# Rescheduling the mean-bias matmuls and bias sums of the later batches on the tensor and vector engines

A Trainium2 kernel in raw Bass, reviewed for correctness before it was run.

## The reference

~~~python
import numpy as np
import jax
import jax.numpy as jnp
def _softmax(x, axis=-1):
    return jax.nn.softmax(x, axis=axis)
def _gelu(x):
    return jax.nn.gelu(x, approximate=True)
def _silu(x):
    return jax.nn.silu(x)
def _sigmoid(x):
    return jax.nn.sigmoid(x)
def _layernorm(x, axis=-1, eps=1e-05):
    m = jnp.mean(x, axis=axis, keepdims=True)
    v = jnp.var(x, axis=axis, keepdims=True)
    return (x - m) / jnp.sqrt(v + eps)
def _scatter_add(tgt, idx, src, axis=0):
    return tgt.at[idx].add(src)
def _segment_sum(src, seg, n):
    return jax.ops.segment_sum(src, seg, n)
kernel_name = 'mk_cond_resid_d1_seqx_r2_4806c4'
def setup_inputs(seed: int=0):
    np.random.seed(seed)
    _w = jnp.asarray
    def _rec_inputs():
        import jax
        import jax.numpy as jnp
        _rk = jax.random.key(seed)
        x = 0.000341 + 1 * jax.random.normal(jax.random.fold_in(_rk, 1), (4, 1024, 512), jnp.float32)
        _lenS = 1024 - jax.random.randint(jax.random.fold_in(_rk, 7), (4,), 0, max(1, 1024 // 4) + 1, jnp.int32)
        _lenS2 = 1024 - jax.random.randint(jax.random.fold_in(_rk, 8), (4,), 0, max(1, 1024 // 4) + 1, jnp.int32)
        cond_512 = -0.003599 + 1.01223 * jax.random.normal(jax.random.fold_in(_rk, 11), (4, 256), jnp.float32)
        return (x, cond_512)
    x, cond_512 = _rec_inputs()
    def _L0_cond_setup():
        import jax, jax.numpy as jnp
        import numpy as np
        B, L, D = (8, 1024, 512)
        key = jax.random.key(seed)
        k0, k1, k2, k3 = jax.random.split(key, 4)
        hidden0 = jax.random.normal(k0, (B, D // 2), dtype=jnp.float32)
        hidden1 = jax.random.normal(k1, (B, D // 2), dtype=jnp.float32)
        x = jax.random.normal(k2, (B, L, D), dtype=jnp.float32)
        W = jax.random.normal(k3, (3 * D, D), dtype=jnp.float32) * (1.0 / np.sqrt(3 * D))
        b = jnp.zeros((D,), dtype=jnp.float32)
        return {'hidden0': hidden0, 'hidden1': hidden1, 'x': x, 'W': W, 'b': b}
    _L0_cond_all = _L0_cond_setup()
    _L0_cond_in = {k: v for k, v in _L0_cond_all.items() if k in ('W', 'b')}
    del _L0_cond_all
    return {'x': x, 'cond_512': cond_512, 'L0_cond_W': _L0_cond_in['W'], 'L0_cond_b': _L0_cond_in['b']}
def reference(x, cond_512, L0_cond_W, L0_cond_b):
    import jax
    import jax.numpy as jnp
    def _L0_cond_ref(hidden0, hidden1, x, W, b):
        import jax, jax.numpy as jnp
        import numpy as np
        B, L, D = (8, 1024, 512)
        hidden = jnp.concatenate([hidden0, hidden1], axis=-1)
        x_mean = jnp.mean(x, axis=1, keepdims=True)
        ones_L = jnp.ones((1, L, 1), dtype=x.dtype)
        fused = jnp.concatenate([x, x_mean * ones_L, hidden[:, None, :] * ones_L], axis=-1)
        relation = jax.nn.relu(jnp.einsum('bld,do->blo', fused, W) + b)
        return relation
    x = x + _L0_cond_ref(cond_512, cond_512, x, L0_cond_W, L0_cond_b)
    return x
_drawn_inputs = setup_inputs
def setup_inputs(seed=0):
    import zlib
    import numpy as np
    out = dict(_drawn_inputs(seed))
    spreads = {'L0_cond_b': (0.0, 0.1)}
    factors = {}
    for name, (base, spread) in spreads.items():
        noise = np.random.default_rng([zlib.crc32(name.encode()), seed]).standard_normal(out[name].shape)
        drawn = base * np.exp(spread * noise) if base else spread * noise
        out[name] = jnp.asarray(drawn.astype(out[name].dtype))
    for name, factor in factors.items():
        out[name] = (out[name] * factor).astype(out[name].dtype)
    return out
~~~

## The kernel before

This version passed the check below.

~~~python
from contextlib import ExitStack
import concourse.bass as bass
from concourse import mybir
F32 = mybir.dt.float32
F32R = mybir.dt.float32r
BF16 = mybir.dt.bfloat16
ALU = mybir.AluOpType
ACT = mybir.ActivationFunctionType
P = 128
Q = 32
NQ = P // Q
ORDER = (0, 2, 1, 3)
LOW, HIGH = (0, 1), (2, 3)
NL = 512
HL = NL // 2
LB = NL // Q
XT_BANKS = 2
Y_BANKS = 4
SLOTS = 4
RELU_RING = 8
BACK_RING = 4
WARM = 10
def build(nc, x, cond, w, bvec, out):
    B, L, D = x.shape
    C = cond.shape[1]
    NK = D // P
    H = L // NL
    G = B * H
    CK = C // P
    LAST = G - 1
    assert D == NK * P and D == NQ * NK * Q and H == 2 and w.shape == (3 * D, D) and 2 * C == D
    assert B == 4 and NK % XT_BANKS == 0 and NK == Y_BANKS == BACK_RING and RELU_RING == H * NK
    PARTS = ((0, P), (P, P), (2 * P, 2 * P))
    FIRST = ((0, 0), (0, 1), (0, 2), (1, 0), (1, 1), (0, 3), (1, 2), (1, 3)) + tuple((2, k) for k in range(NK))
    pieces = [(0, *PARTS[part], k) for part, k in FIRST]
    pieces += [(g, 0, NL, k) for g in range(1, G) for k in range(NK)]
    def pieces_to(g):
        return 0 if isinstance(g, int) and g == 0 else NK * g + NK * (len(PARTS) - 1)
    tiles = [(g, t) for g in range(1, LAST) for t in range(NK)]
    SAVED = NK + 2
    X_FROM, X_BEHIND = 0, 3
    def has_x_step(n, shift=0):
        return 0 <= n - X_FROM - shift < NK * (G - SLOTS)
    BIAS_FROM, RELU_FROM, X0_FROM = 4, 9, 9
    xv = x.rearrange("b (h lb lm) (j e) -> (b h) j lm lb e", h=H, lm=Q, j=NQ)
    ov = out.rearrange("b (h lb lm) (j e) -> (b h) j lm lb e", h=H, lm=Q, j=NQ)
    NR = NL // P
    x_rows = x.rearrange("b (h r p) o -> (b h) p r o", h=H, p=P)
    out_rows = out.rearrange("b (h r p) o -> (b h) p r o", h=H, p=P)
    wv = w[0:2 * D, :].rearrange("(s j k m) o -> s j m k o", s=2, j=NQ, m=Q)
    w3v = w[2 * D:3 * D, :].rearrange("(r p k) o -> r p k o", r=2, k=CK)
    cv = cond.rearrange("b (j e) -> j b e", j=NQ)
    bias_line = nc.dram_tensor("bias_line", [2, D], F32).ap()
    DVE_T = NK // 2
    W1_COUNT = [16 * 2] + [16] * (NK - 1)
    def by_tile(rows):
        return rows.rearrange("p (j t m) -> p t j m", j=NQ, t=NK)
    def as_tiles(rows):
        return rows.rearrange("p t (j m) -> p t j m", j=NQ)
    with ExitStack() as ctx:
        def sb(name, shape, dt=F32):
            return ctx.enter_context(nc.sbuf_tensor(name, shape, dt))
        def psum(name, shape):
            return ctx.enter_context(nc.psum_tensor(name, shape, F32))
        def sem(name):
            return ctx.enter_context(nc.semaphore(name))
        xa = sb("xa", [P, G, LB, P])
        w1 = sb("w1", [P, NK, D])
        w2 = sb("w2", [P, NK, D])
        w3 = sb("w3", [P, 2, CK, D])
        w2x = sb("w2x", [P, 2, D])
        ones = sb("ones", [P, Q])
        w1h = sb("w1h", [P, NK, NK, P], F32R)
        w1l = sb("w1l", [P, NK, NK, P], F32R)
        xh = sb("xh", [P, SLOTS, NK, NL], F32R)
        xl = sb("xl", [P, SLOTS, NK, NL], F32R)
        relu_t = sb("relu_t", [P, RELU_RING, NL])
        back = sb("back", [P, BACK_RING, LB, Q])
        cond_c = sb("cond_c", [P, Q, CK])
        cond_t = sb("cond_t", [P, CK, Q])
        b_row = sb("b_row", [P, P])
        xsum = sb("xsum", [P, G + len(PARTS) - 1, NK])
        bsum = sb("bsum", [P, NK])
        last_bias = sb("last_bias", [P, D])
        two_rows = sb("two_rows", [P, P])
        two_rows_r = sb("two_rows_r", [P, P], F32R)
        last_hl = sb("last_hl", [P, D // 2], F32R)
        const_row = sb("const_row", [P, P])
        bias_row = sb("bias_row", [P, 2, P])
        bias = sb("bias", [P, B, NK, Q])
        warm = sb("warm", [P, NL], BF16)
        act_warm = sb("act_warm", [P, 1])
        ps_xt = psum("ps_xt", [P, XT_BANKS, NL])
        ps_y = psum("ps_y", [P, Y_BANKS, NL])
        ps_const = psum("ps_const", [P, NL])
        ps_mean = psum("ps_mean", [P, NL])
        x0_landed = [sem(f"x0_landed{h}") for h in range(len(PARTS))]
        x_landed = [sem(f"x_landed{g}") for g in range(G)]
        w1_landed = [sem(f"w1_landed{k}") for k in range(NK)]
        w2_landed, w3_landed = sem("w2_landed"), sem("w3_landed")
        cond_landed, b_landed = sem("cond_landed"), sem("b_landed")
        stored = sem("stored")
        warm_zeroed, cond_zeroed, ones_set = sem("warm_zeroed"), sem("cond_zeroed"), sem("ones_set")
        w1h_ready, w1h_rest_ready, w1l_ready = sem("w1h_ready"), sem("w1h_rest_ready"), sem("w1l_ready")
        cond_spread, const_summed, const_ready = sem("cond_spread"), sem("const_summed"), sem("const_ready")
        parts_summed, bsum_ready = sem("parts_summed"), sem("bsum_ready")
        w2x_step = sem("w2x_step")
        mean_done, bias_summed, bias_ready = sem("mean_done"), sem("bias_summed"), sem("bias_ready")
        xt_ready, xh_ready, xl_ready = sem("xt_ready"), sem("xh_ready"), sem("xl_ready")
        y_ready, y_free, relu_done = sem("y_ready"), sem("y_free"), sem("relu_done")
        turned_back, added = sem("turned_back"), sem("added")
        last_x_landed = sem("last_x_landed")
        bias_stored, last_bias_landed = sem("bias_stored"), sem("last_bias_landed")
        first_x_landed, first_biased = sem("first_x_landed"), sem("first_biased")
        first_relu_done, first_added = sem("first_relu_done"), sem("first_added")
        last_biased, last_added = sem("last_biased"), sem("last_added")
        rows_zeroed, rows_set, rows_ready = sem("rows_zeroed"), sem("rows_set"), sem("rows_ready")
        last_hi_ready, last_hl_ready = sem("last_hi_ready"), sem("last_hl_ready")
        def load_x0(eng, part, quadrants):
            l, nl = PARTS[part]
            lbs = slice(l // Q, (l + nl) // Q)
            for j in quadrants:
                eng.dma_start(xa[Q * j:Q * j + Q, 0, lbs], xv[0, j, :, lbs]).then_inc(x0_landed[part], 16)
        def load_x(eng, g, quadrants):
            for j in quadrants:
                eng.dma_start(xa[Q * j:Q * j + Q, g], xv[g, j]).then_inc(x_landed[g], 16)
        def load_w1(eng, k, first, end):
            eng.dma_start(w1[Q * first:Q * end, k], wv[0, first:end, :, k]).then_inc(w1_landed[k], 16)
        def load_w2(eng, k):
            eng.dma_start(w2[:, k], wv[1, :, :, k]).then_inc(w2_landed, 16)
        first_y = w1
        first_x = xa[:, 0].rearrange("p lb e -> p (lb e)").rearrange("p (r o) -> p r o", r=NR)
        last_x = w3[:].rearrange("p r k o -> p (r k) o")
        def store_last(eng, r, cols, added_steps):
            eng.wait_ge(last_added, added_steps)
            eng.dma_start(out_rows[LAST, :, r, cols], last_x[:, r, cols]).then_inc(stored, 16)
        def mean_bank(b):
            return (ps_mean, ps_const)[b % 2]
        block = ctx.enter_context(nc.Block())
        @block.sync
        def _(sp):
            load_x0(sp, 0, LOW)
            load_w1(sp, 0, 0, NQ // 2)
            load_x0(sp, 1, LOW)
            for k in range(1, NK):
                load_w1(sp, k, 0, NQ)
            load_x0(sp, 2, ORDER)
            load_x(sp, 1, ORDER)
            sp.wait_ge(cond_zeroed, 1)
            for j in range(NQ):
                sp.dma_start(cond_c[Q * j:Q * j + B], cv[j].rearrange("b (m k) -> b m k", k=CK)).then_inc(cond_landed, 16)
            load_x(sp, 2, ORDER)
            for k in range(NK):
                load_w2(sp, k)
            for j in range(NQ):
                sp.dma_start(b_row[Q * j:Q * j + Q], bvec[P * j:P * j + P].partition_broadcast(Q)).then_inc(b_landed, 16)
            load_x(sp, 3, ORDER)
            for r in range(2):
                sp.dma_start(w3[:, r], w3v[r]).then_inc(w3_landed, 16)
            load_x(sp, 4, ORDER)
            load_x(sp, 5, ORDER)
            sp.wait_ge(bias_summed, 1)
            for j in range(NQ):
                sp.dma_start(bias_line[0, P * j:P * j + P], bias_row[Q * j, 0]).then_inc(bias_stored, 16)
            load_x(sp, 6, ORDER)
            sp.wait_ge(bias_stored, 16 * NQ)
            sp.dma_start(last_bias[:], bias_line[0].partition_broadcast(P)).then_inc(last_bias_landed, 16)
            load_x(sp, 7, ORDER)
            sp.wait_ge(xt_ready, pieces_to(1))
            for r in range(NR):
                sp.dma_start(first_x[:, r], x_rows[0, :, r]).then_inc(first_x_landed, 16)
            sp.wait_ge(const_summed, 1)
            for r in range(NR):
                sp.dma_start(last_x[:, r], x_rows[LAST, :, r]).then_inc(last_x_landed, 16)
            for g in range(1, LAST):
                if g == LAST - 2:
                    sp.wait_ge(bias_summed, B)
                    for j in range(NQ):
                        sp.dma_start(bias_line[1, P * j:P * j + P], bias_row[Q * j + B - 1, 1]).then_inc(bias_stored, 16)
                    sp.wait_ge(bias_stored, 16 * 2 * NQ)
                    sp.wait_ge(first_biased, NR)
                    sp.dma_start(last_bias[:], bias_line[1].partition_broadcast(P)).then_inc(last_bias_landed, 16)
                sp.wait_ge(added, NK * g)
                for j in ORDER:
                    sp.dma_start(ov[g, j], xa[Q * j:Q * j + Q, g]).then_inc(stored, 16)
                if g == LAST - 4:
                    for r in range(NR):
                        sp.wait_ge(first_added, r + 1)
                        sp.dma_start(out_rows[0, :, r], first_x[:, r]).then_inc(stored, 16)
            for r in range(NR - 1):
                store_last(sp, r, slice(0, D), r + 1)
            store_last(sp, NR - 1, slice(D // 2, D), NR + 1)
            sp.wait_ge(stored, 16 * (NR + NQ * (LAST - 1) + NR + 1))
        @block.gpsimd
        def _(pool):
            nc.gpsimd.memset(cond_c[:], 0.0).then_inc(cond_zeroed, 1)
            for k in range(NK):
                pool.wait_ge(w1h_ready, k + 1)
                pool.wait_ge(w1h_rest_ready, k + 1)
                nc.gpsimd.tensor_tensor(as_tiles(w1l[:, k]), by_tile(w1[:, k]), as_tiles(w1h[:, k]),
                                        ALU.subtract).then_inc(w1l_ready, 1)
            def residual(g, t, n):
                pool.wait_ge(turned_back, n)
                rows = xa[:, g, :, Q * t:Q * t + Q]
                nc.gpsimd.tensor_tensor(rows, rows, back[:, t], ALU.add).then_inc(added, 1)
            for n, (g, t) in enumerate(tiles):
                residual(g, t, n + 1)
                r = n - BIAS_FROM
                if 0 <= r < NR:
                    pool.wait_ge(y_free, r + 1)
                    pool.wait_ge(last_bias_landed, 16)
                    nc.gpsimd.tensor_tensor(first_y[:, r], first_y[:, r], last_bias[:], ALU.add).then_inc(first_biased, 1)
                r = n - X0_FROM
                if 0 <= r < NR:
                    pool.wait_ge(first_relu_done, r + 1)
                    pool.wait_ge(first_x_landed, 16 * NR)
                    nc.gpsimd.tensor_tensor(first_x[:, r], first_x[:, r], first_y[:, r], ALU.add).then_inc(first_added, 1)
        @block.scalar
        def _(act):
            load_x0(act, 0, HIGH)
            act.wait_ge(ones_set, 1)
            nc.scalar.activation(act_warm[:], ones[:, 0:1], ACT.Relu)
            load_w1(act, 0, NQ // 2, NQ)
            load_x0(act, 1, HIGH)
            def w1_high(k):
                act.wait_ge(w1_landed[k], W1_COUNT[k])
                nc.scalar.activation(as_tiles(w1h[:, k])[:, 0:DVE_T], by_tile(w1[:, k])[:, 0:DVE_T], ACT.Copy).then_inc(w1h_ready, 1)
            def x_high(n):
                g, l, nl, k = pieces[n]
                part = g + len(PARTS) - 1 if g else min(l // P, len(PARTS) - 1)
                act.wait_ge(xt_ready, n + 1)
                nc.scalar.activation(xh[:, g % SLOTS, k, l:l + nl], ps_xt[:, n % XT_BANKS, 0:nl], ACT.Copy,
                                     accum_out=xsum[:, part, k:k + 1]).then_inc(xh_ready, 1)
            def save_first(r):
                act.wait_ge(y_ready, r + 1)
                act.wait_ge(w1l_ready, r + 1)
                nc.scalar.activation(first_y[:, r].rearrange("p (j t m) -> p t j m", j=NQ, t=NK),
                                     ps_y[:, r].rearrange("p (t j m) -> p t j m", t=NK, j=NQ), ACT.Copy).then_inc(y_free, 1)
            def save(n):
                act.wait_ge(y_ready, NK + n + 1)
                nc.scalar.activation(relu_t[:, n], ps_y[:, tiles[n][1]], ACT.Copy).then_inc(y_free, 1)
            def relu(n):
                g, t = tiles[n]
                products, slot = ps_y[:, t], n % RELU_RING
                if n < SAVED:
                    act.wait_ge(y_free, NK + n + 1)
                    products = relu_t[:, slot]
                else:
                    act.wait_ge(y_ready, NK + n + 1)
                    if n >= RELU_RING:
                        act.wait_ge(turned_back, n + 1 - RELU_RING)
                if n == 0 or (g % H == 0 and t == 0):
                    act.wait_ge(bias_ready, g // H + 1)
                nc.scalar.activation(relu_t[:, slot], products, ACT.Relu,
                                     bias=bias[:, g // H, t, g // H:g // H + 1]).then_inc(relu_done if n < SAVED else y_free, 1)
            x_high(0)
            w1_high(0)
            for n in range(1, 5):
                x_high(n)
            w1_high(1)
            x_high(5)
            x_high(6)
            w1_high(2)
            x_high(7)
            w1_high(3)
            x_high(8)
            x_high(9)
            save_first(0)
            x_high(10)
            save_first(1)
            x_high(11)
            n_x = pieces_to(1)
            x_high(n_x)
            x_high(n_x + 1)
            save_first(2)
            save_first(3)
            x_high(n_x + 2)
            x_high(n_x + 3)
            n_x = pieces_to(H)
            x_high(n_x)
            x_high(n_x + 1)
            save(0)
            save(1)
            x_high(n_x + 2)
            x_high(n_x + 3)
            save(2)
            save(3)
            n_x = pieces_to(H + 1)
            x_high(n_x)
            x_high(n_x + 1)
            save(4)
            x_high(n_x + 2)
            x_high(n_x + 3)
            save(5)
            n_x = pieces_to(SLOTS)
            assert SAVED == 6
            for n in range(len(tiles)):
                relu(n)
                if has_x_step(n, X_BEHIND - X_FROM):
                    x_high(n_x)
                    n_x += 1
                r = n - RELU_FROM
                if 0 <= r < NR:
                    act.wait_ge(first_biased, r + 1)
                    nc.scalar.activation(first_y[:, r], first_y[:, r], ACT.Relu).then_inc(first_relu_done, 1)
            act.wait_ge(rows_set, 2)
            nc.scalar.activation(two_rows_r[:], two_rows[:], ACT.Copy).then_inc(rows_ready, 1)
            act.wait_ge(last_bias_landed, 16 * 2)
            nc.scalar.activation(last_hl[:], last_bias[:, D // 2:D], ACT.Copy).then_inc(last_hi_ready, 1)
            store_last(act, NR - 1, slice(0, D // 2), NR)
        @block.vector
        def _(dve):
            def turn_x(n):
                g, l, nl, k = pieces[n]
                if k == 0:
                    if g == 0:
                        dve.wait_ge(x0_landed[min(l // P, len(PARTS) - 1)], 16 * NQ)
                    else:
                        dve.wait_ge(x_landed[g], 16 * NQ)
                if n >= XT_BANKS:
                    dve.wait_ge(xl_ready, n + 1 - XT_BANKS)
                nc.vector.transpose(ps_xt[:, n % XT_BANKS, 0:nl],
                                    xa[:, g, l // Q:(l + nl) // Q, Q * k:Q * k + Q]).then_inc(xt_ready, 1)
            def x_low(n):
                g, l, nl, k = pieces[n]
                dve.wait_ge(xh_ready, n + 1)
                nc.vector.tensor_tensor(xl[:, g % SLOTS, k, l:l + nl], ps_xt[:, n % XT_BANKS, 0:nl],
                                        xh[:, g % SLOTS, k, l:l + nl], ALU.subtract).then_inc(xl_ready, 1)
            def turn_back(n):
                if n < SAVED:
                    dve.wait_ge(relu_done, n + 1)
                else:
                    dve.wait_ge(y_free, NK + n + 1)
                if n >= BACK_RING:
                    dve.wait_ge(added, n + 1 - BACK_RING)
                nc.vector.transpose(back[:, n % BACK_RING], relu_t[:, n % RELU_RING].rearrange("p (lb om) -> p lb om", om=Q)
                                    ).then_inc(turned_back, 1)
            def mean_terms(b):
                if b == 0:
                    for part in range(1, len(PARTS)):
                        if part > 1:
                            dve.wait_ge(parts_summed, part - 1)
                        nc.vector.tensor_tensor(xsum[:, part], xsum[:, part - 1], xsum[:, part], ALU.add).then_inc(parts_summed, 1)
                    dve.wait_ge(w2_landed, 16 * NK)
                    dve.wait_ge(parts_summed, len(PARTS) - 1)
                else:
                    dve.wait_ge(w2x_step, NK * b)
                    if b > 1:
                        dve.wait_ge(mean_done, b - 1)
                total = w2x[:, b % 2]
                first = H * b + len(PARTS) - 1
                nc.vector.tensor_tensor(bsum[:], xsum[:, first], xsum[:, first + 1], ALU.add).then_inc(bsum_ready, 1)
                dve.wait_ge(bsum_ready, b + 1)
                nc.vector.tensor_scalar(total, w2[:, 0], bsum[:, 0:1], None, ALU.mult).then_inc(w2x_step, 1)
                for k in range(1, NK):
                    dve.wait_ge(w2x_step, NK * b + k)
                    nc.vector.scalar_tensor_tensor(out=total, in0=w2[:, k], scalar=bsum[:, k:k + 1], in1=total,
                                                   op0=ALU.mult, op1=ALU.add).then_inc(w2x_step, 1)
            def last_rows(step, r, y, cols):
                biased = relu_t[:, r, cols]
                dve.wait_ge(y_ready, NK * LAST + step)
                nc.vector.tensor_tensor(biased, y, last_bias[:, cols], ALU.add).then_inc(last_biased, 1)
                dve.wait_ge(last_biased, step)
                nc.vector.scalar_tensor_tensor(out=last_x[:, r, cols], in0=biased, scalar=0.0, in1=last_x[:, r, cols],
                                               op0=ALU.max, op1=ALU.add).then_inc(last_added, 1)
            def sum_bias(b):
                dve.wait_ge(mean_done, b + 1)
                row = bias_row[:, min(b, 1)]
                nc.vector.scalar_tensor_tensor(out=row, in0=mean_bank(b)[:, 0:P], scalar=1.0 / L, in1=const_row[:],
                                               op0=ALU.mult, op1=ALU.add).then_inc(bias_summed, 1)
                dve.wait_ge(bias_summed, b + 1)
                nc.vector.transpose(bias[:, b], row.rearrange("p (t b) -> p t b", b=Q)).then_inc(bias_ready, 1)
            def turn_and_split(first, end):
                for n in range(first, end):
                    early = n + 1 < end and pieces[n + 1][3] > 0
                    if early:
                        turn_x(n + 1)
                    x_low(n)
                    if n + 1 < end and not early:
                        turn_x(n + 1)
            nc.vector.memset(warm[:], 0.0).then_inc(warm_zeroed, 1)
            nc.vector.memset(ones[:], 1.0).then_inc(ones_set, 1)
            nc.vector.memset(two_rows[:], 0.0).then_inc(rows_zeroed, 1)
            dve.wait_ge(rows_zeroed, 1)
            for p in (0, P // 2):
                nc.vector.memset(two_rows[p:p + 1], 1.0).then_inc(rows_set, 1)
            def w1_rest(k):
                dve.wait_ge(w1_landed[k], W1_COUNT[k])
                nc.vector.tensor_copy(as_tiles(w1h[:, k])[:, DVE_T:NK], by_tile(w1[:, k])[:, DVE_T:NK]).then_inc(w1h_rest_ready, 1)
            turn_x(0)
            turn_x(1)
            w1_rest(0)
            x_low(0)
            turn_x(2)
            x_low(1)
            turn_x(3)
            x_low(2)
            turn_x(4)
            x_low(3)
            w1_rest(1)
            turn_x(5)
            x_low(4)
            turn_x(6)
            x_low(5)
            turn_x(7)
            w1_rest(2)
            x_low(6)
            w1_rest(3)
            x_low(7)
            turn_x(8)
            turn_and_split(8, pieces_to(1))
            turn_x(pieces_to(1))
            turn_and_split(pieces_to(1), pieces_to(H))
            dve.wait_ge(cond_landed, 16 * NQ)
            nc.vector.transpose(cond_t[:], cond_c[:].rearrange("p m k -> p k m")).then_inc(cond_spread, 1)
            turn_x(pieces_to(H))
            turn_and_split(pieces_to(H), pieces_to(H + 1))
            mean_terms(0)
            n_x = pieces_to(H + 1)
            turn_x(n_x)
            turn_and_split(n_x, n_x + NK)
            mean_terms(1)
            dve.wait_ge(const_summed, 1)
            dve.wait_ge(b_landed, 16 * NQ)
            nc.vector.tensor_tensor(const_row[:], ps_const[:, 0:P], b_row[:], ALU.add).then_inc(const_ready, 1)
            dve.wait_ge(const_ready, 1)
            sum_bias(0)
            sum_bias(1)
            n_x = pieces_to(SLOTS)
            for n in range(len(tiles)):
                if n == 2 * NK + 1:
                    sum_bias(2)
                elif n == 4 * NK + 2:
                    sum_bias(3)
                turn_back(n)
                if has_x_step(n):
                    k = (n - X_FROM) % NK
                    if k == 0:
                        turn_x(n_x)
                    if k < NK - 1:
                        turn_x(n_x + 1)
                    x_low(n_x)
                    n_x += 1
                    if pieces_to(SLOTS + H) == n_x:
                        mean_terms(2)
                    elif pieces_to(SLOTS + 2 * H) == n_x:
                        mean_terms(3)
            dve.wait_ge(last_bias_landed, 16 * 2)
            dve.wait_ge(last_x_landed, 16 * NR)
            for r in range(NR - 1):
                if r == NR - 2:
                    low = slice(P // 2, P)
                    dve.wait_ge(last_hi_ready, 1)
                    nc.vector.tensor_tensor(last_hl[low], last_bias[low, D // 2:D], last_hl[low], ALU.subtract).then_inc(last_hl_ready, 1)
                last_rows(r + 1, r, ps_y[:, r].rearrange("p (t j m) -> p j t m", t=NK, j=NQ), slice(0, D))
            last_rows(NR, NR - 1, ps_y[:, NR - 1, 0:D // 2], slice(0, D // 2))
            dve.wait_ge(y_ready, NK * LAST + NR + 1)
            rest = last_x[:, NR - 1, D // 2:D]
            nc.vector.scalar_tensor_tensor(out=rest, in0=ps_y[:, 0, 0:D // 2], scalar=0.0, in1=rest,
                                           op0=ALU.max, op1=ALU.add).then_inc(last_added, 1)
        @block.tensor
        def _(pe):
            pe.wait_ge(warm_zeroed, 1)
            for _n in range(WARM):
                nc.tensor.matmul(ps_mean[:], warm[:, 0:P], warm[:], start=True, stop=True)
            def mm(t, ls, lhs, rhs, start=False, stop=False):
                return nc.tensor.matmul(ps_y[:, t, ls], lhs, rhs, start=start, stop=stop, skip_group_check=True)
            def product(slot, k, t, ls=slice(0, NL)):
                mm(t, ls, w1h[:, k, t], xh[:, slot, k, ls], start=(k == 0))
                mm(t, ls, w1h[:, k, t], xl[:, slot, k, ls])
                return mm(t, ls, w1l[:, k, t], xh[:, slot, k, ls], stop=(k == NK - 1))
            def tile(g, slot, t):
                for k in range(NK):
                    if t == 0:
                        pe.wait_ge(xl_ready, pieces_to(g) + k + 1)
                    last = product(slot, k, t)
                last.then_inc(y_ready, 1)
            def mean_bias(b):
                if b == 1:
                    pe.wait_ge(const_ready, 1)
                elif b > 1:
                    pe.wait_ge(bias_ready, b - 1)
                pe.wait_ge(w2x_step, NK * b + NK)
                for j in range(NQ):
                    last = nc.tensor.matmul(mean_bank(b)[Q * j:Q * j + Q, 0:P], ones[:, 0:Q], w2x[:, b % 2, P * j:P * j + P], start=True, stop=True)
                last.then_inc(mean_done, 1)
            def first_rows(k, r, x, w, start=False, stop=False):
                return nc.tensor.matmul(ps_y[:, r], x[:, 0, k, P * r:P * r + P], w[:, k], start=start, stop=stop, skip_group_check=True)
            def first_low(k, stop=False):
                pe.wait_ge(w1l_ready, k + 1)
                for r in (0, 1):
                    last = first_rows(k, r, xh, w1l, stop=stop)
                    if stop:
                        last.then_inc(y_ready, 1)
            for k in range(NK):
                pe.wait_ge(w1h_ready, k + 1)
                pe.wait_ge(w1h_rest_ready, k + 1)
                for r in (0, 1):
                    piece = FIRST.index((r, k))
                    pe.wait_ge(xh_ready, piece + 1)
                    first_rows(k, r, xh, w1h, start=(k == 0))
                    pe.wait_ge(xl_ready, piece + 1)
                    first_rows(k, r, xl, w1h)
                if k == 0:
                    first_low(0)
                elif k > 1:
                    first_low(k - 1)
            first_low(NK - 1, stop=True)
            for k in range(NK):
                piece = FIRST.index((2, k))
                pe.wait_ge(xh_ready, piece + 1)
                if k == NK - 1:
                    pe.wait_ge(xl_ready, piece + 1)
                    for r in (2, 3):
                        first_rows(k, r, xh, w1h)
                        first_rows(k, r, xl, w1h)
                        first_rows(k, r, xh, w1l, stop=True).then_inc(y_ready, 1)
                    break
                for r in (2, 3):
                    first_rows(k, r, xh, w1h, start=(k == 0))
                pe.wait_ge(xl_ready, piece + 1)
                for r in (2, 3):
                    first_rows(k, r, xl, w1h)
                    first_rows(k, r, xh, w1l)
            pe.wait_ge(y_free, 2)
            for k in range(NK):
                pe.wait_ge(xl_ready, pieces_to(1) + k + 1)
                for t in (0, 1):
                    last = product(1, k, t)
                    if k == NK - 1:
                        last.then_inc(y_ready, 1)
            for t in (2, 3):
                pe.wait_ge(y_free, t + 1)
                tile(1, 1, t)
            def const_product():
                pe.wait_ge(cond_spread, 1)
                pe.wait_ge(w3_landed, 16 * 2)
                for r in range(2):
                    for k in range(CK):
                        for j in range(NQ):
                            last = nc.tensor.matmul(ps_const[Q * j:Q * j + Q, 0:P], cond_t[:, k], w3[:, r, k, P * j:P * j + P],
                                                    start=(r == 0 and k == 0), stop=(r == 1 and k == CK - 1))
                last.then_inc(const_summed, 1)
            for t in range(NK):
                pe.wait_ge(y_free, NK + t + 1)
                for k in range(NK):
                    if t == 0:
                        pe.wait_ge(xl_ready, pieces_to(H) + k + 1)
                    elif t == 2 and k == NK // 2:
                        const_product()
                        mean_bias(0)
                    elif t == 3 and k == NK // 2:
                        mean_bias(1)
                    last = product(H % SLOTS, k, t)
                last.then_inc(y_ready, 1)
            for g in range(H + 1, LAST):
                for t in range(NK):
                    pe.wait_ge(y_free, NK * (g - 1) + t + 1)
                    for k in range(NK):
                        if t == 0:
                            pe.wait_ge(xl_ready, pieces_to(g) + k + 1)
                        last = product(g % SLOTS, k, t)
                    last.then_inc(y_ready, 1)
                    if g == 2 * H and t == 2:
                        mean_bias(2)
                    elif g == 3 * H and t == 1:
                        mean_bias(3)
            def last_product(y, k, r, cols_h, cols_l, start, stop):
                rows = slice(P * r, P * r + P)
                slot = LAST % SLOTS
                nc.tensor.matmul(y, xh[:, slot, k, rows], cols_h, start=start, stop=False, skip_group_check=True)
                nc.tensor.matmul(y, xh[:, slot, k, rows], cols_l, start=False, stop=False, skip_group_check=True)
                return nc.tensor.matmul(y, xl[:, slot, k, rows], cols_h, start=False, stop=stop, skip_group_check=True)
            for r in range(NR - 1):
                pe.wait_ge(y_free, NK * (LAST - 1) + r + 1)
                for k in range(NK):
                    if r == 0:
                        pe.wait_ge(xl_ready, pieces_to(LAST) + k + 1)
                    last = last_product(ps_y[:, r], k, r, w1h[:, k], w1l[:, k], k == 0, k == NK - 1)
                last.then_inc(y_ready, 1)
            for half in range(2):
                if half == 0:
                    pe.wait_ge(y_free, NK * LAST)
                else:
                    pe.wait_ge(last_biased, 1)
                y = ps_y[:, (NR - 1) * (1 - half), 0:D // 2]
                if half == 1:
                    pe.wait_ge(rows_ready, 1)
                    pe.wait_ge(last_hl_ready, 1)
                    nc.tensor.matmul(y, two_rows_r[:], last_hl[:], start=True, stop=False, skip_group_check=True)
                for k in range(NK):
                    js = slice(half * NQ // 2, (half + 1) * NQ // 2)
                    cols_h = w1h[:, k].rearrange("p t (j m) -> p j t m", j=NQ)[:, js]
                    cols_l = w1l[:, k].rearrange("p t (j m) -> p j t m", j=NQ)[:, js]
                    last = last_product(y, k, NR - 1, cols_h, cols_l, k == 0 and half == 0, k == NK - 1)
                last.then_inc(y_ready, 1)
_INS = ['x', 'cond_512', 'L0_cond_W', 'L0_cond_b']
_OUTS = [((4, 1024, 512), 'float32')]
def kernel(**inputs):
    import numpy as _np
    import concourse.bacc as _bacc
    from concourse import mybir as _mybir
    from concourse.bass_utils import run_bass_kernel_spmd as _run
    nc = _bacc.Bacc("TRN2", target_bir_lowering=False, num_devices=1)
    arrays, args = {}, []
    for name in _INS:
        a = _np.ascontiguousarray(inputs[name])
        arrays[f"in_{name}_dram"] = a
        args.append(nc.dram_tensor(f"in_{name}_dram", a.shape, _mybir.dt.from_np(a.dtype), kind="ExternalInput").ap())
    for i, (shape, dtype) in enumerate(_OUTS):
        dt = _mybir.dt.from_np(_np.dtype(dtype))
        args.append(nc.dram_tensor(f"out_{i}_dram", shape, dt, kind="ExternalOutput").ap())
    build(nc, *args)
    r = _run(nc, [arrays], core_ids=[0])
    return r.results[0]["out_0_dram"]
~~~

## The change

The change moves the bias work of the last batch later, so that it interferes less with the steady stream of product tiles. On the vector engine `sum_bias(3)` now runs at `n == 5 * NK`, directly before the first tile that belongs to batch 3. On the tensor engine the mean product for that batch is issued after tile `t == 2` of group `3 * H`, and the dispatch inside the main tile loop becomes a single branch.

~~~diff
--- before.py
+++ after.py
@@ -429,9 +429,9 @@
             n_x = pieces_to(SLOTS)
             for n in range(len(tiles)):
                 if n == 2 * NK + 1:
                     sum_bias(2)
-                elif n == 4 * NK + 2:
+                elif n == 5 * NK:
                     sum_bias(3)
                 turn_back(n)
                 if has_x_step(n):
                     k = (n - X_FROM) % NK
@@ -560,11 +560,9 @@
                         if t == 0:
                             pe.wait_ge(xl_ready, pieces_to(g) + k + 1)
                         last = product(g % SLOTS, k, t)
                     last.then_inc(y_ready, 1)
-                    if g == 2 * H and t == 2:
-                        mean_bias(2)
-                    elif g == 3 * H and t == 1:
+                    if g == 3 * H and t == 2:
                         mean_bias(3)
             def last_product(y, k, r, cols_h, cols_l, start, stop):
                 rows = slice(P * r, P * r + P)
                 slot = LAST % SLOTS
~~~

## The check

The check is the build for the chip, then a run in the instruction-level simulator with its race detector on. The run must end, and the outputs must be finite and agree with the reference within bounds. The ways it can end:

A. it passes
B. a data race: two accesses to the same memory (SBUF, PSUM or DRAM) that nothing orders, a PSUM bank conflict among them
C. a semaphore race: a wait that different increments can meet, or an increment or clear that is not ordered with a wait and can change what the wait sees
D. deadlock or hang: instructions wait on each other for ever, whether the build finds the cycle, the simulator stops, or the run times out
E. NaN or inf turns up in an output or on the way
F. wrong values: finite, but they differ from the reference by more than the check allows
G. a read of memory that was never written or still holds another tile's data, or an access out of bounds
H. the build refuses the kernel: no space, an operand or instruction that the hardware rules do not allow, or a check of the builder such as low-precision accumulation
I. the chip stops the program with an error

## The review, before the run

Constants: B=4, NK=4, H=2, G=8, LAST=7 and SAVED=6. `tiles` holds 24 entries, with g = n//4 + 1 and t = n%4.

**`mean_done`: increments against waits (least trusted).** Only `mean_bias(b)` increments it, through `last.then_inc(mean_done, 1)`.
- The old kernel called `mean_bias` for b = 0, 1, 2 and 3.
- After the change, b = 0 and 1 are still issued inside the g = H tiles. The loop `for g in range(H + 1, LAST)` keeps only `if g == 3 * H and t == 2: mean_bias(3)`.
- No call to `mean_bias(2)` is left, so the total is 3.
- The vector engine still runs `sum_bias(2)` at `n == 2 * NK + 1` = 9 with `dve.wait_ge(mean_done, b + 1)`, which needs 3. It runs `sum_bias(3)` at n = 20, which needs 4. The second wait can never be met.

**Can `mean_bias(3)` supply the third increment in time?** It waits for `w2x_step` >= NK*3+NK = 16.
- Steps 13 to 16 come from `mean_terms(3)`, which DVE issues when `pieces_to(SLOTS + 2 * H) == n_x`, that is, at the end of trip n = 15.
- DVE is in order and is held at n = 9, so `w2x_step` stops at 12. `mean_terms(2)` at n = 7 did run, since it needs only `w2x_step` >= 8 and `mean_done` >= 1.
- `mean_bias(3)` also waits for `bias_ready` >= 2, which is met. The `w2x_step` wait alone closes a cycle: DVE waits on PE's third `mean_done`, and PE would wait on DVE's `w2x_step` 16.

**What the other engines do meanwhile.**
- DVE reaches n = 9. `x_low` of relative piece 8 at n = 8 needs the `x_high` that ACT issues after `relu(11)`. `relu(11)` needs `y_ready` >= 16 and `turned_back` >= 4, both of which are met, so it runs.
- ACT stops at `relu(12)` (g = 4, t = 0), where `act.wait_ge(bias_ready, g // H + 1)` asks for 3 and `bias_ready` is 2.
- PE finishes g = 4, because it needs `y_free` up to 16 and relu(11) brings it to 16. At g = 5, t = 0 it waits for `y_free` >= 17, which `relu(12)` would give. PE never even reaches g = 6.
- GpSimd stops at `residual` for n = 9, which waits for `turned_back` >= 10 while the count is 9.
- SP stops in its store loop at g = 3, at `sp.wait_ge(added, NK * g)` = 12 while `added` is 9.
- All five streams are blocked, and nothing outstanding can release them.

**The moved `sum_bias(3)` by itself.** n = 20 is the first tile of g = 6, and `turn_back(20)` follows it in program order. `mean_bias(3)` after g = 6, t = 2 would need `y_free` >= 23, so `relu(18)`, which uses batch 2's bias. Had `mean_bias(2)` remained, this placement would not close a cycle.

SP waits for `bias_summed` >= B only at g = LAST-2 = 5. Nothing that `sum_bias(3)` depends on lies behind that wait.

**Buffers up to the stop.**
- `w2x[:, 0]` is rewritten by `mean_terms(2)` only after `mean_done` >= 1. This is unchanged.
- `ps_mean` is read by `sum_bias(0)` before `bias_ready` 1. No later write to it occurs before the stop.
- The rings `relu_t`, `back`, `xh`, `xl` and `ps_xt`, and the banks of `ps_y`, keep the order of the passing version, as no other wait moved.

**Semaphore races.** `mean_done` is raised by one engine in program order and each wait names a single count, so no two increments compete.

**Shapes, dtypes, build rules, numerics.** No operand or instruction form changed. If execution got past the wait, `sum_bias(2)` would read a bank without batch 2's mean, but the wait holds it back first.

Chances: A 1, B 1, C 1, D 95, E 0, F 1, G 1, H 0, I 0.

Forecast: D

## The result

The version deadlocked.

~~~text
DeadlockException: Deadlock detected!
simulate(): machine quiescent with 12 timeline(s) still parked — deadlock:
  core 0 I-1161: parked on SemWait { wait: SyncWait { sync_type: semaphore, id: 139, ant_name: Some("y_free"), wait_mode: sem_ge_imm, wait_value: Some(17), wait_reg: None }, receive_overhead_ns: 12 }
  core 0 I-135: parked on SemWait { wait: SyncWait { sync_type: semaphore, id: 142, ant_name: Some("added"), wait_mode: sem_ge_imm, wait_value: Some(12), wait_reg: None }, receive_overhead_ns: 0 }
  core 0 I-225: parked on SemWait { wait: SyncWait { sync_type: semaphore, id: 141, ant_name: Some("turned_back"), wait_mode: sem_ge_imm, wait_value: Some(10), wait_reg: None }, receive_overhead_ns: 35 }
  core 0 I-227: parked on DeviceAcquire { device: Engine { engine: Pool, component: WAIT_STAGE }, role: OTHER, parts: DeviceParts { mask: 65535, mode: 0 } }
  core 0 I-412: parked on SemWait { wait: SyncWait { sync_type: semaphore, id: 134, ant_name: Some("bias_ready"), wait_mode: sem_ge_imm, wait_value: Some(3), wait_reg: None }, receive_overhead_ns: 8 }
  core 0 I-414: parked on DeviceAcquire { device: Engine { engine: Activation, component: WAIT_STAGE }, role: OTHER, parts: DeviceParts { mask: 65535, mode: 0 } }
  core 0 I-416: parked on DeviceAcquire { device: Engine { engine: Activation, component: WAIT_STAGE }, role: OTHER, parts: DeviceParts { mask: 65535, mode: 0 } }
  core 0 I-418: parked on DeviceAcquire { device: Engine { engine: Activation, component: WAIT_STAGE }, role: OTHER, parts: DeviceParts { mask: 65535, mode: 0 } }
  core 0 I-699: parked on SemWait { wait: SyncWait { sync_type: semaphore, id: 132, ant_name: Some("mean_done"), wait_mode: sem_ge_imm, wait_value: Some(3), wait_reg: None }, receive_overhead_ns: 7 }
  core 0 I-701: parked on DeviceAcquire { device: Engine { engine: DVE, component: WAIT_STAGE }, role: OTHER, parts: DeviceParts { mask: 65535, mode: 0 } }
  core 0 I-703: parked on DeviceAcquire { device: Engine { engine: DVE, component: WAIT_STAGE }, role: OTHER, parts: DeviceParts { mask: 65535, mode: 0 } }
  Core 0: DVE waits for PE, PE waits for ACT, ACT waits for DVE.
  Core 0: DVE is stuck at I-699 (TensorScalarPtr, kernel.py:369): mean_done (Sem132) is 2 and must be >= 3. PE I-1264 (Matmult, kernel.py:485) would add 1, but comes 90 instructions after I-1161, where PE is stuck.
  Core 0: PE is stuck at I-1161 (EventSemaphore, just before kernel.py:467): y_free (Sem139) is 16 and must be >= 17. ACT I-412 (Activation, kernel.py:254) would add 1, but ACT is stuck at it; 11 more instructions would add to it.
[cut]
~~~

## The repair

A later version passed the same check. Against the failing version:

~~~diff
--- before.py
+++ after.py
@@ -559,6 +559,8 @@
                     for k in range(NK):
                         if t == 0:
                             pe.wait_ge(xl_ready, pieces_to(g) + k + 1)
+                        elif g == 2 * H and t == NK - 1 and k == 1:
+                            mean_bias(2)
                         last = product(g % SLOTS, k, t)
                     last.then_inc(y_ready, 1)
                     if g == 3 * H and t == 2:
~~~

## Why

**The fault.** The change deletes two lines on the tensor engine, `if g == 2 * H and t == 2:` and its body `mean_bias(2)`. The branch after it becomes the only one left. The call for batch 2 is then made nowhere, while the vector engine still runs `sum_bias(2)`.

**The arithmetic.** `mean_done` is raised once per call, by `last.then_inc(mean_done, 1)`. Calls remain for b = 0, 1 and 3, so the total over the whole program is 3. `sum_bias(2)` waits for `b + 1` = 3 and `sum_bias(3)` for 4, which can never be reached. The first wait already fails, because the third increment now belongs to `mean_bias(3)`, placed after tile t = 2 of g = 6.

**The ring, in code order.** With NK = 4, `tiles` index n is g = n // 4 + 1 and t = n % 4.
- DVE comes to `sum_bias(2)` at n = 9. It waits there with `mean_done` at 2. The transpose that raises `bias_ready` to 3 comes later in the same call.
- ACT has passed `relu(11)`, which brought `y_free` to 4 + 12 = 16. At `relu(12)` (g = 4, t = 0) it waits for `bias_ready` 3. The increment of `y_free` to 17 is on the activation behind that wait.
- PE has finished g = 4. At g = 5, t = 0 it waits for 4·4 + 0 + 1 = 17 on `y_free`. `mean_bias(3)`, the next increment of `mean_done`, lies behind that wait.

So DVE waits for PE, PE for ACT and ACT for DVE, as the tool says. Its remark that 11 more instructions would add to `y_free` fits `relu(13)` to `relu(23)`. GpSimd (`turned_back` 10, n = 9) and SP (`added` 12, g = 3) are only held up downstream.

**The tool's holder.** The tool names PE I-1264 as the instruction that would add 1. By count that is in `mean_bias(3)`, the wrong batch. Clearing the way to it would not cure the kernel. It waits for `w2x_step` 16, whose last four steps come from `mean_terms(3)` at the end of DVE trip n = 15, behind n = 9. Even past that, the count would end at 3 against a wait for 4.

**The repair.** It adds `elif g == 2 * H and t == NK - 1 and k == 1:` with `mean_bias(2)`. The missing producer is back, and the total is 4 again. The call is reachable:
- Tile g = 4, t = 3 needs `y_free` 16, which `relu(11)` gives without the batch 2 bias.
- Inside the call, `bias_ready` >= 1 is met by `sum_bias(0)`.
- `w2x_step` >= 12 is met by `mean_terms(2)`, issued at the end of DVE trip n = 7, before the wait at n = 9.

The call sits in the middle of a tile, as `mean_bias(0)` and `mean_bias(1)` already do. It writes `ps_mean` while the tile accumulates in `ps_y`. This cures the fault: no wait was weakened, and batch 2's mean is computed again.

**Lines with no part in it.** `elif n == 5 * NK:` for `sum_bias(3)`, and the new place of `mean_bias(3)` after t = 2, stand unchanged in the version that passed.

**Not settled.** Whether putting `mean_bias(2)` back at its old place, after g = 4, t = 2, would pass together with the two moves was not run. Its waits are the same, and that tile comes earlier. The gain in time, if any, is not shown.

## On a chip

The kernel would hang on a chip too, since the waits are the kernel's own semaphore instructions and no engine can raise `mean_done` to 3. This rests on the code and on the Trainium skill's page "Debugging Trainium Hangs", which lists an unsatisfiable set of semaphore waits among the causes of a hang; a chip run was not made.

## The review in hindsight

The review was right, and the deciding step was to count the callers of `mean_bias` in the new code instead of judging the new positions: "No call to `mean_bias(2)` is left, so the total is 3." It then asked whether the remaining third increment could arrive in time. It closed that question twice, with `w2x_step` 16 and with `y_free` 17.

Its predicted stopping points match the tool's for all five streams: `mean_done` 3 on DVE, `bias_ready` 3 on ACT, `y_free` 17 on PE, `turned_back` 10 on GpSimd and `added` 12 on SP. Its judgement that the new place of `mean_bias(3)` closes no cycle once `mean_bias(2)` is back agrees with the repaired version, which keeps that place and passes.

## What to carry to other kernels

When a change moves or merges branches that call a numbered step, list the calls left for every index and compare the total of increments with the largest wait on that semaphore. A missing producer can be masked, because a later call's increment may look like the one the waiter needs; check whether that later call can itself run while the waiter is stopped. When a deadlock report names the instruction that would add the missing count, work out which call it belongs to before moving it.
